# A change to a kernel

A Trainium2 kernel in raw Bass. Each change is traced through the code before it is run; then its result is given, and at the end why.

## The inputs

From the reference program:

~~~python
kernel_name = 'mk_adj_ffn_d4_adj_r2_3319c2'
~~~

The reference program's inputs, by name, type and shape:

~~~text
x: float32 [1354, 128]
adj: float32 [1354, 1354]
L0_gnn_W: float32 [128, 128]
L0_ffn_ln_w: float32 [128]
L0_ffn_ln_b: float32 [128]
L0_ffn_W: float32 [128, 128]
L0_ffn_b: float32 [128]
L1_gnn_W: float32 [128, 128]
L1_gnn_b: float32 [128]
L1_ffn_ln1_w: float32 [128]
L1_ffn_ln2_w: float32 [128]
L1_ffn_wq: float32 [128, 128]
L1_ffn_wk: float32 [64, 128]
L1_ffn_wv: float32 [64, 128]
L1_ffn_wo: float32 [128, 128]
L1_ffn_router_w: float32 [8, 128]
L1_ffn_w1: float32 [8, 341, 128]
L1_ffn_w2: float32 [8, 128, 341]
L1_ffn_w3: float32 [8, 341, 128]
L2_gnn_W: float32 [128]
L2_ffn_router_w1: float32 [128, 64]
L2_ffn_router_b1: float32 [64]
L2_ffn_router_w2: float32 [64, 6]
L2_ffn_router_b2: float32 [6]
L2_ffn_expert_w1: float32 [6, 128, 128]
L2_ffn_expert_b1: float32 [6, 128]
L2_ffn_expert_w2: float32 [6, 128, 128]
L2_ffn_expert_b2: float32 [6, 128]
L2_ffn_expert_w3: float32 [6, 128, 128]
L2_ffn_expert_b3: float32 [6, 128]
L3_gnn_W: float32 [128, 128]
L3_ffn_Wr: float32 [128, 8]
L3_ffn_br: float32 [8]
L3_ffn_W1: float32 [8, 128, 128]
L3_ffn_b1: float32 [8, 128]
L3_ffn_g1: float32 [8, 128]
L3_ffn_be1: float32 [8, 128]
L3_ffn_m1: float32 [8, 128]
L3_ffn_v1: float32 [8, 128]
L3_ffn_W2: float32 [8, 128, 128]
L3_ffn_b2: float32 [8, 128]
L3_ffn_g2: float32 [8, 128]
L3_ffn_be2: float32 [8, 128]
L3_ffn_m2: float32 [8, 128]
L3_ffn_v2: float32 [8, 128]
L3_ffn_Wo: float32 [8, 128, 128]
L3_ffn_bo: float32 [8, 128]
~~~

## The kernel

This version passes the check below. Parts that the changes do not touch are left out, as marked.

~~~python
from contextlib import ExitStack
import numpy as np
import concourse.bass as bass
from concourse import mybir
F32 = mybir.dt.float32
F32R = mybir.dt.float32r
ALU = mybir.AluOpType
ACT = mybir.ActivationFunctionType
AX = mybir.AxisListType
P = 128
T = 1354
NT = -(-T // P)
TP = NT * P
GROUPS = [range(4 * g, min(4 * g + 4, NT)) for g in range(-(-NT // 4))]
NG = len(GROUPS)
WIDTH = [P * len(g) for g in GROUPS]
COLS = [slice(512 * g, 512 * g + WIDTH[g]) for g in range(NG)]
FG = [range(3 * g, min(3 * g + 3, NT)) for g in range(-(-NT // 3))]
NF = len(FG)
FCOLS = [slice(P * g[0], P * (g[-1] + 1)) for g in FG]
EPS_LN = 1e-5
ITERS = 30
HID = 3 * P
# ... lines 24 to 28 left out
HEADS, KV_HEADS, HD = 4, 2, 32
# ... lines 30 to 50 left out
def expert_slots(eng, experts, lag, work, after=None):
# ... lines 52 to 57 left out
        if after and n in after:
# ... lines 59 to 67 left out
def build(nc, d, out, adj_lo_dram):
    ctx = ExitStack()
    with ctx:
        def sb(name, shape, dt=F32):
            return ctx.enter_context(nc.sbuf_tensor(name, shape, dt))
        def sem(name):
            return ctx.enter_context(nc.semaphore(name))
        adj_hi = sb("adj_hi", [P, NT, TP], F32R)
        adj_lo = sb("adj_lo", [P, NT, TP], F32R)
        x = sb("x", [P, TP])
        xn = sb("xn", [P, TP])
        split_hi = sb("split_hi", [P, TP], F32R)
        split_lo = sb("split_lo", [P, TP], F32R)
        R = [sb(f"work{i}", [P, TP]) for i in range(5)]
        ident = sb("ident", [P, P])
        ident_r = sb("ident_r", [P, P], F32R)
        ones = sb("ones", [P, P])
# ... lines 85 to 106 left out
        k_pad = sb("k_pad", [P, 1])
        mxc = sb("mxc", [P, NT * HEADS, NG])
# ... lines 109 to 112 left out
        first = sb("first", [P, NT, 8])
        second = sb("second", [P, NT, 8])
        score = sb("score", [P, NT, 8])
        wgt = sb("wgt", [P, NT, 8])
        descend = sb("descend", [P, 8])
        rt = sb("rt", [P, 6, NT])
        w_raw = R[0][:, 0:2 * HID]
        w_hi = [sb(f"w_hi{i}", [P, 2 * HID], F32R) for i in range(2)]
        w_lo = [sb(f"w_lo{i}", [P, 2 * HID], F32R) for i in range(2)]
# ... lines 122 to 127 stand in the diff
        par3 = sb("par3", [P, 4, 8])
        bn = sb("bn", [P, 10, 8])
        r2_w1 = sb("r2_w1", [P, P])
        r2_hi = sb("r2_hi", [P, P], F32R)
        r2_lo = sb("r2_lo", [P, P], F32R)
        r2_b1 = sb("r2_b1", [P, 1])
        r2_w2 = sb("r2_w2", [P, 8])
        r2_b2 = sb("r2_b2", [P, 8])
        r3_w = sb("r3_w", [P, 8])
# ... lines 137 to 153 left out
        PS = [ctx.enter_context(nc.psum_tensor(f"bank{b}", [P, 512], F32)) for b in range(8)]
# ... lines 155 to 159 left out
        s_adj_out = sem("adj_lo_stored")
# ... lines 161 to 196 left out
        s_tt = sem("operand_transposed")
        s_thi = sem("operand_hi_ready")
        s_tlo = sem("operand_lo_ready")
        s_small2 = sem("small2_loaded")
# ... lines 201 to 208 left out
        s_vc = sem("v_copied")
        s_qr = sem("q_roped")
        s_qh = sem("q_hi_ready")
        s_ql = sem("q_lo_ready")
        s_kr = sem("k_roped")
        s_kh = sem("k_hi_ready")
        s_kl = sem("k_lo_ready")
        s_stack = sem("qk_stacked")
        s_mx = sem("scores_for_max")
        s_mxr = sem("scores_reduced")
        s_m = sem("max_ready")
        s_mt = sem("max_transposed")
        s_mrow = sem("max_rows_placed")
        s_sc = sem("scores_ready")
        s_e = sem("exp_ready")
# ... lines 224 to 229 stand in the diff
        s_lgp = sem("router_product")
        s_lg = sem("logits_shifted")
        s_ex = sem("router_exp")
        s_wgt = sem("expert_weights_ready")
        s_hid = sem("router_hidden_product")
        s_hidc = sem("router_hidden_ready")
        s_m2 = sem("top2_difference")
        s_e2 = sem("top2_exp")
# ... lines 238 to 260 left out
        QS = [adj_lo[:, h, :] for h in range(HEADS)]
        KS = [adj_lo[:, HEADS + v, :] for v in range(KV_HEADS)]
        QH, QL, KHL = (adj_lo[:, HEADS + KV_HEADS + n, :] for n in range(3))
        VA = R[0][:].rearrange("p (t v c) -> p t v c", v=KV_HEADS, c=2 * HD)
# ... lines 265 to 267 left out
        MT = R[4][:, 0:512].rearrange("p (t h c) -> p t h c", h=HEADS, c=HD)
        HB = [[R[1 + j][:, 512 * b:512 * b + 512] for j in range(3)] for b in range(2)]
        SB = [R[4][:, 512 * b:512 * b + 512] for b in range(2)]
        SMALL2 = [(a_w, "a_w"), (a_ln1, "a_ln1"), (a_ln2, "a_ln2"), (a_wo, "a_wo"), (a_router, "a_router"), (mask_f, "mask"),
                  (k_pad, "k_pad"), (descend, "descend"), (par2, "par2"), (bn, "bn"), (r2_w1, "r2_w1"), (r2_b1, "r2_b1"),
                  (r2_w2, "r2_w2"), (r2_b2, "r2_b2"), (r3_w, "r3_w"), (r3_b, "r3_b"), (b3, "b3")]
        def max_pieces(g, h):
            for t in GROUPS[g]:
                for c in range(g + 1):
                    yield t, 512 * c, (512 if c < g else (t - 4 * g + 1) * P), c
# ... lines 278 to 283 stand in the diff
        for g in range(NG):
            for h in range(HEADS):
                ahead = list(max_pieces(g + 1, h)) if g + 1 < NG else []
                steps = list(key_steps(g))
                for n, step in enumerate(steps):
                    schedule.append(("key", g, h, step))
                    take = len(ahead) // (len(steps) - n)
                    schedule += [("max", g + 1, h, piece) for piece in ahead[:take]]
                    ahead = ahead[take:]
                schedule.append(("head", g, h, None))
            if g + 1 < NG:
                schedule.append(("rows", g + 1, 0, None))
        block = ctx.enter_context(nc.Block())
        @block.sync
        def _(sp):
            for t, src in ((ident, "ident"), (f0_wt, "f0_wt"), (f0_lnw, "f0_lnw"), (f0_lnb, "f0_lnb"), (f0_b, "f0_b")):
                sp.dma_start(t[:], d[src]).then_inc(s_small, 16)
            sp.dma_start(x[:].rearrange("p (t c) -> p t c", c=P),
                         d["x"].rearrange("(t p) c -> p t c", p=P)).then_inc(s_x, 16)
            for k in range(NT):
                if k >= 4:
                    sp.wait_ge(s_adj_lo, k - 3)
                sp.dma_start(R[k % 4][:], d["adj_t"][k * P:(k + 1) * P, :]).then_inc(s_adj[k % 4], 16)
            for t, src in ((gnn_w, "gnn_w"), (l1_bias, "l1_bias"), (l2_scale, "l2_scale")):
# ... lines 308 to 332 stand in the diff
            sp.wait_ge(s_adj_out, 16)
            sp.wait_ge(s_tt, 2 * NG)
            moe_up(0)
            sp.wait_ge(s_mlo, 1)
            moe_up(1)
            with sp.Fori(0, E1 // 2 - 1) as i:
                for s in range(2):
                    sp.wait_ge(s_mlo, i * 2 + (s + 2))
                    moe_up(i * 2 + (s + 2))
                    sp.wait_ge(s_my, i * 6 + 3 * (s + 1))
                    moe_down(i * 2 + (s + 2), s)
                    sp.dma_start(adj_lo[:, bass.ds(i * 2 + s, 1), :].bitcast(F32), adj_lo_dram[:, bass.ds(i * 2 + s, 1), :]).then_inc(s_reload, 16)
            sp.dma_start(adj_lo[:, E1 - 2:NT, :].bitcast(F32), adj_lo_dram[:, E1 - 2:NT, :]).then_inc(s_reload, 16)
            for n, experts, src in ((0, E2, "l2_w"), (1, E3, "l3_w")):
                sems = s_exp[n]
                loaded = (sems["even_loaded"], sems["odd_loaded"])
                def load(e, s):
                    sp.dma_start(w2[s].rearrange("p (a n) -> p a n", a=1), d[src][:, bass.ds(e, 1), :]).then_inc(loaded[s], 16)
                if n == 0:
                    sp.wait_ge(s_my, NG * E1)
                else:
                    sp.wait_ge(s_exp[0]["product3"], 3 * E2)
                load(0, 0)
                load(1, 1)
                with sp.Fori(0, experts // 2 - 1) as i:
                    for s in range(2):
                        sp.wait_ge(sems["product3"], i * 6 + 3 * (s + 1))
                        load(i * 2 + (s + 2), s)
        @block.tensor
        def _(pe):
            mm = nc.tensor.matmul
            pe.wait_ge(s_consts, 2)
            for k in range(NT):
                pe.wait_ge(s_adj_hi, k + 1)
                pe.wait_ge(s_adj_lo, k + 1)
                for g in range(NG):
                    mm(PS[g][:, 0:WIDTH[g]], ones_r[:], adj_hi[:, k, COLS[g]], start=(k == 0), stop=False)
                    last = mm(PS[g][:, 0:WIDTH[g]], ones_r[:], adj_lo[:, k, COLS[g]], start=False, stop=(k == NT - 1))
            last.then_inc(s_deg_row, 1)
            pe.wait_ge(s_f0_m, 2)
            mm(PS[7][:, 0:P], mean_w[:], f0_m[:], start=True, stop=True)
            mm(PS[7][:, P:2 * P], f0_lnb_b[:], f0_wt[:], start=True, stop=True).then_inc(s_f0_mm, 1)
            pe.wait_ge(s_deg_sb, 1)
            for t in range(NT):
                last = mm(PS[6][:, t:t + 1], R[4][0:1, t * P:(t + 1) * P], ones[0:1, 0:1], start=True, stop=True)
# ... lines 378 to 397 left out
            def tile_product(k, c, first, end):
                dst = PS[c][:, 0:WIDTH[c]]
                mm(dst, tile(split_hi, k), adj_hi[:, k, COLS[c]], start=first, stop=False)
                mm(dst, tile(split_hi, k), adj_lo[:, k, COLS[c]], start=False, stop=False)
                return mm(dst, tile(split_lo, k), adj_hi[:, k, COLS[c]], start=False, stop=end)
            def self_product(k, stop=False):
                dst = tile(PS[k // 4], k % 4)
                mm(dst, tile(split_hi, k), ident_r[:], start=False, stop=False)
                return mm(dst, tile(split_lo, k), ident_r[:], start=False, stop=stop)
            def mix(q, w):
                for g in range(NG):
                    pe.wait_ge(s_aggt, NG * q + g + 1)
                    for t in GROUPS[g]:
                        dst = tile(PS[3 + g], t % 4)
                        if w is None:
                            last = nc.tensor.transpose(dst, tile(R[1], t), ident[:])
                        else:
                            last = mm(dst, tile(R[1], t), gnn_w[:, w, :], start=True, stop=True)
# ... lines 416 to 420 left out
            def slot(place, count, valid):
                if valid(2):
                    g = place(2)
                    pe.wait_ge(s_h2, count(2))
                    for n, t in enumerate(FG[g]):
                        last = nc.tensor.transpose(tile(PS[g], n), tile(R[0], t), ident[:])
                    last.then_inc(s_tr, 1)
                if valid(1):
                    g = place(1)
                    pe.wait_ge(s_ht, count(1))
                    for n, t in enumerate(FG[g]):
                        last = mm(tile(PS[NF + g], n), tile(R[2], t), f0_m[:], start=True, stop=True)
# ... lines 433 to 436 left out
            def transpose_operand(n):
                for g in range(NG):
# ... lines 439 to 441 left out
                    last.then_inc(s_tt, 1)
            def three(dst, a_hi, a_lo, b_hi, b_lo, start=True, stop=True):
                mm(dst, a_hi, b_hi, start=start, stop=False)
                mm(dst, a_hi, b_lo, start=False, stop=False)
                return mm(dst, a_lo, b_hi, start=False, stop=stop)
            transpose_operand(0)
            pe.wait_ge(s_wlo, 1)
            for g in range(NG):
                pe.wait_ge(s_tlo, NG if g == 1 else g + 1)
                if g == 2:
                    pe.wait_ge(s_kr, 1)
                banks = (0, 1, 2) if g == 1 else (3, 4, 5)
                for n, b in enumerate(banks):
                    w = slice(P * n, P * (n + 1))
                    last = three(PS[b][:, 0:WIDTH[g]], a_whi[:, w], a_wlo[:, w], split_hi[:, COLS[g]], split_lo[:, COLS[g]])
                last.then_inc(s_q, 1)
                if g == 2:
                    pe.wait_ge(s_vc, 1)
                for t in GROUPS[g]:
# ... lines 461 to 469 stand in the diff
                kt, o = step
                pe.wait_ge(s_e, n + 1)
                mm(PS[5 + (g * HEADS + h) % 2][0:2 * HD, o:WIDTH[g]], VA[:, kt, h // 2, :], PT[n % 3][:, 0:WIDTH[g] - o],
                   start=first_key, stop=last_key).then_inc(s_pv, 1)
            for kind, g, h, item in schedule:
                if kind == "max":
                    t, k0, width, c = item
                    if n_max >= 3:
                        pe.wait_ge(s_mxr, n_max - 2)
                    dst = PS[n_max % 3]
                    last = mm(dst[:, 0:width], QS[h][0:96, t * P:(t + 1) * P], KS[h // 2][0:96, k0:k0 + width], start=True, stop=c < g)
                    if c == g:
                        last = mm(dst[:, width - P:width], ident_r[:], mask[:, 0:P], start=False, stop=True)
# ... lines 483 to 488 stand in the diff
                    last.then_inc(s_mt, 1)
                elif kind == "key":
# ... lines 491 to 496 stand in the diff
                    diagonal = kt >= 4 * g
                    last = mm(dst[:, 0:WIDTH[g] - o], KS[h // 2][:, kt * P:(kt + 1) * P], QS[h][:, 512 * g + o:512 * g + WIDTH[g]],
                              start=True, stop=not diagonal)
                    if diagonal:
                        last = mm(dst[:, 0:P], ident_r[:], mask[:, P:2 * P], start=False, stop=True)
                    last.then_inc(s_sc, 1)
                    if kt == 0 and n_head >= 2:
                        pe.wait_ge(s_yl, n_head - 1)
# ... lines 505 to 511 left out
            for g in range(NG):
# ... lines 513 to 515 left out
                for t in GROUPS[g]:
                    last = mm(tile(PS[g], t % 4), tile(YT, t), a_wo[:], start=True, stop=True)
# ... lines 518 to 523 left out
            def moe(unit):
                up, down = unit(0), unit(-1)
                if up:
# ... lines 527 to 529 left out
                    for j in range(3):
                        wait_count(pe, s_mh, up.n * 3 + (j - 1))
                        for b in (0, 2):
                            w = slice(HID * (b // 2) + P * j, HID * (b // 2) + P * (j + 1))
                            last = three(PS[b + (up.parity + j) % 2][:, 0:WIDTH[g]], w_hi[s][:, w], w_lo[s][:, w], split_hi[:, COLS[g]], split_lo[:, COLS[g]])
                        last.then_inc(s_mp, 1)
                if down:
# ... lines 537 to 541 left out
                    for t in GROUPS[g]:
                        for j in range(3):
                            last = mm(tile(PS[4 + down.parity], t % 4), tile(HB[down.parity][j], t % 4), w2[s][:, j * P:(j + 1) * P],
# ... lines 545 to 551 left out
            def bias_slots(n, experts):
                def transposed(g):
# ... lines 554 to 556 left out
                    for t in GROUPS[g]:
                        last = mm(PS[7][0:experts, (t % 4) * P:(t % 4 + 1) * P], wgt[:, t, 0:experts], ident[:], start=True, stop=True)
                    last.then_inc(s_wt, 1)
                def product(g):
# ... lines 561 to 563 left out
                    for t in GROUPS[g]:
                        last = mm(tile(PS[6], t % 4), R[3][0:experts, t * P:(t + 1) * P], b3[0:experts, n, :], start=True, stop=True)
# ... lines 566 to 572 left out
            def expert_layer(n, experts):
                sems = s_exp[n]
                def work(unit):
                    one, two, three_ = unit(0), unit(-1), unit(-2)
                    if one:
                        if one.group == 0:
                            pe.wait_ge(sems["w1_lo"], one.expert + 1)
                        three(PS[one.parity][:, 0:WIDTH[one.group]], w_hi[one.slot][:, 0:P], w_lo[one.slot][:, 0:P],
                              split_hi[:, COLS[one.group]], split_lo[:, COLS[one.group]]).then_inc(sems["product1"], 1)
                    if two:
                        pe.wait_ge(sems["hidden1"], two.n + 1)
                        mm(PS[2 + two.parity][:, 0:WIDTH[two.group]], w2[two.slot][:, P:2 * P], HB[two.parity][0][:, 0:WIDTH[two.group]],
                           start=True, stop=True).then_inc(sems["product2"], 1)
                    if three_:
                        pe.wait_ge(sems["hidden2"], three_.n + 1)
                        wait_count(pe, sems["accumulated"], three_.n - 1)
                        for t in GROUPS[three_.group]:
                            last = mm(tile(PS[4 + three_.parity], t % 4), tile(HB[three_.parity][1], t % 4), w2[three_.slot][:, 2 * P:3 * P],
# ... lines 591 to 597 left out
            for g in range(NG):
                three(PS[3 + g][:, 0:WIDTH[g]], r2_hi[:], r2_lo[:], split_hi[:, COLS[g]], split_lo[:, COLS[g]]).then_inc(s_hid, 1)
            for t in range(NT):
                if t % 4 == 0:
                    pe.wait_ge(s_hidc, t // 4 + 1)
                last = mm(PS[6][:, t * 8:t * 8 + E2], R[1][0:64, t * P:(t + 1) * P], r2_w2[0:64, 0:E2], start=True, stop=True)
# ... lines 604 to 615 left out
        def _(act):
# ... lines 617 to 621 left out
            for k in range(NT):
                act.wait_ge(s_adj[k % 4], 16 * (k // 4 + 1))
                nc.scalar.activation(adj_hi[:, k, :], R[k % 4][:], ACT.Copy).then_inc(s_adj_hi, 1)
            act.wait_ge(s_deg_row, 1)
            for g in range(NG):
                ins = nc.scalar.activation(R[4][0:1, COLS[g]], PS[g][0:1, 0:WIDTH[g]], ACT.Copy)
            ins.then_inc(s_deg_sb, 1)
            def hi_part(n):
                for g in range(NG):
                    act.wait_ge(s_feat, NG * n + g + 1)
                    nc.scalar.activation(split_hi[:, COLS[g]], R[0][:, COLS[g]], ACT.Copy).then_inc(s_hi, 1)
            def copy_aggregate(q):
                for g in range(NG):
                    act.wait_ge(s_agg, NG * q + g + 1)
                    if q == 2:
                        ins = nc.scalar.activation(R[1][:, COLS[g]], PS[g][:, 0:WIDTH[g]], ACT.Identity, scale=l2_scale[:, 0:1])
                    else:
                        ins = nc.scalar.activation(R[1][:, COLS[g]], PS[g][:, 0:WIDTH[g]], ACT.Copy)
                    ins.then_inc(s_aggt, 1)
            hi_part(0)
            copy_aggregate(0)
            for g in range(NG):
                act.wait_ge(s_relu, g + 1)
# ... lines 645 to 650 stand in the diff
                    c = FCOLS[place(3)]
                    act.wait_ge(s_h1, count(3))
                    nc.scalar.activation(R[1][:, c], R[0][:, c], ACT.Sigmoid, scale=1 / GAIN).then_inc(s_sg, 1)
                if valid(4):
                    c = FCOLS[place(4)]
                    act.wait_ge(s_h, count(4))
                    nc.scalar.activation(R[1][:, c], R[0][:, c], ACT.Tanh, scale=1 / GAIN).then_inc(s_t, 1)
                if valid(2):
                    g = place(2)
# ... lines 660 to 665 stand in the diff
                act.wait_ge(s_pre, g + 1)
                nc.scalar.activation(R[2][:, COLS[g]], R[2][:, COLS[g]], ACT.Tanh).then_inc(s_tanh1, 1)
            def squares(n):
                for g in range(NG):
                    if n == 0:
                        act.wait_ge(s_xn, g + 1)
                    else:
                        act.wait_ge(s_x2, g + 1)
                    for t in GROUPS[g]:
                        ins = nc.scalar.activation(tile(R[1], t), tile(xn, t), ACT.Square, accum_out=ssq[:, t:t + 1])
                    ins.then_inc(s_sq3, 1)
            def operand_hi(n):
                for g in range(NG):
                    act.wait_ge(s_tt, NG * n + g + 1)
                    nc.scalar.activation(split_hi[:, COLS[g]], PS[g][:, 0:WIDTH[g]], ACT.Copy).then_inc(s_thi, 1)
            act.wait_ge(s_small2, 16 * len(SMALL2))
            nc.scalar.activation(a_whi[:], a_w[:], ACT.Copy, scale=a_ln1[:, 0:1])
            nc.scalar.activation(a_rhi[:], a_router[:], ACT.Copy, scale=a_ln2[:, 0:1])
            nc.scalar.activation(r2_hi[:], r2_w1[:], ACT.Copy)
# ... lines 685 to 690 stand in the diff
                act.wait_ge(s_kr, g + 1)
                nc.scalar.activation(KHL[0:64, COLS[g]], R[2][0:64, COLS[g]], ACT.Copy).then_inc(s_kh, 1)
                act.wait_ge(s_v, g + 1)
# ... lines 694 to 699 stand in the diff
                act.wait_ge(s_pv, keys_before(g, h) + len(list(key_steps(g))))
                if h == 0 and g > 0:
                    act.wait_ge(s_y, g)
                bank = PS[5 + (g * HEADS + h) % 2]
                nc.scalar.activation(YT[HD * h:HD * (h + 1), COLS[g]], bank[0:HD, 0:WIDTH[g]], ACT.Copy)
                nc.scalar.activation(RL[HD * h:HD * (h + 1), 0:WIDTH[g]], bank[HD:2 * HD, 0:WIDTH[g]], ACT.Copy).then_inc(s_yl, 1)
            for kind, g, h, item in schedule:
                if kind == "head":
# ... lines 708 to 715 stand in the diff
                elif kind == "key":
                    kt, o = item
                    act.wait_ge(s_sc, n_key + 1)
                    if n_key >= 3:
                        act.wait_ge(s_pv, n_key - 2)
                    nc.scalar.activation(PT[n_key % 3][:, 0:WIDTH[g] - o], PS[3 + n_key % 2][:, 0:WIDTH[g] - o], ACT.Exp,
                                         scale=float(HD) ** -0.5).then_inc(s_e, 1)
                    n_key += 1
# ... lines 724 to 732 left out
            def split_moe(s, count):
                act.wait_ge(s_raw, count)
                nc.scalar.activation(w_hi[s][:], w_raw, ACT.Copy, scale=a_ln2[:, 0:1]).then_inc(s_mhi, 1)
            def moe(unit):
# ... lines 737 to 739 left out
                w = WIDTH[up.group]
# ... lines 741 to 752 left out
            def expert_layer(n, experts, after):
                sems = s_exp[n]
                def hidden(layer, u):
                    act.wait_ge(sems[f"product{layer}"], u.n + 1)
                    w = WIDTH[u.group]
# ... lines 758 to 769 left out
            def split_expert(n, s, count):
                sems = s_exp[n]
                act.wait_ge(sems["odd_loaded" if s else "even_loaded"], count)
                nc.scalar.activation(w_hi[s][:, 0:P], w2[s][:, 0:P], ACT.Copy).then_inc(sems["w1_hi"], 1)
            def transposed_weights(n, experts):
                def copy(g):
                    act.wait_ge(s_wt, NG * n + g + 1)
                    nc.scalar.activation(R[3][0:experts, COLS[g]], PS[7][0:experts, 0:WIDTH[g]], ACT.Copy).then_inc(s_wtc, 1)
# ... lines 778 to 780 left out
            for g in range(NG):
                act.wait_ge(s_hid, g + 1)
                nc.scalar.activation(R[1][:, COLS[g]], PS[3 + g][:, 0:WIDTH[g]], ACT.Relu, bias=r2_b1[:, 0:1]).then_inc(s_hidc, 1)
# ... lines 784 to 795 left out
        def _(pool):
# ... lines 797 to 803 left out
            nc.gpsimd.memset(ones[:], 1.0)
            link(nc.gpsimd.memset(mean_w[:], 1 / P))
            nc.gpsimd.memset(f0_lnb_b[:], 1.0).then_inc(s_consts, 1)
            def rstd(n, scale=None):
                for g in range(NG):
                    c = slice(GROUPS[g][0], GROUPS[g][-1] + 1)
# ... lines 810 to 819 left out
                    if isinstance(scale, float):
                        ins = nc.gpsimd.tensor_scalar(rss[:, c], rs[:, c], scale, None, ALU.mult)
                    else:
                        ins = nc.gpsimd.tensor_tensor(rss[:, c], rs[:, c], scale[:, c], ALU.mult)
# ... lines 824 to 826 left out
            for g in range(NG):
                c = slice(GROUPS[g][0], GROUPS[g][-1] + 1)
# ... lines 829 to 832 left out
            def slot(place, count, valid):
                if valid(1):
                    g = place(1)
                    c = slice(FG[g][0], FG[g][-1] + 1)
# ... lines 837 to 842 left out
                    pool.wait_ge(s_t, count(4))
                    nc.gpsimd.tensor_tensor(R[0][:, c], R[0][:, c], R[1][:, c], ALU.add).then_inc(s_h1, 1)
            recurrent_slots(pool, slot)
            rstd(2)
            def rms(n):
                for g in range(NG):
                    c = slice(GROUPS[g][0], GROUPS[g][-1] + 1)
                    pool.wait_ge(s_sq3, NG * n + g + 1)
                    link(nc.gpsimd.tensor_scalar(ssq[:, c], ssq[:, c], 1 / P, EPS_RMS, ALU.mult, ALU.add))
# ... lines 852 to 857 stand in the diff
                nc.gpsimd.tensor_tensor(bn[:, v, :], bn[:, v, :], power[:, 0:8], ALU.pow).then_inc(s_bnr, 1)
            rms(1)
            rstd(4)
            rstd(5)
            rstd(6, sinv)
            rstd(7)
        @block.vector
        def _(dve):
            order = [0]
# ... lines 867 to 873 left out
            def norm_stats(src):
                for g in range(NG):
                    for t in GROUPS[g]:
                        ins = nc.vector.bn_stats(stats[:, t, :], tile(src, t))
# ... lines 878 to 881 left out
            def normalise(dst, n, ready, groups=GROUPS):
                for group in groups:
                    dve.wait_ge(s_rstd, NG * n + group[-1] // 4 + 1)
                    for t in group:
                        ins = nc.vector.tensor_scalar(tile(dst, t), tile(x, t), mv[:, t, 0:1], rss[:, t:t + 1], ALU.subtract, ALU.mult)
                    ins.then_inc(ready, 1)
            def lo_part(n):
                for g in range(NG):
                    dve.wait_ge(s_hi, NG * n + g + 1)
                    nc.vector.tensor_tensor(split_lo[:, COLS[g]], R[0][:, COLS[g]], split_hi[:, COLS[g]].bitcast(F32), ALU.subtract).then_inc(s_lo, 1)
            def operand_lo(n):
                for g in range(NG):
                    dve.wait_ge(s_thi, NG * n + g + 1)
                    nc.vector.tensor_tensor(split_lo[:, COLS[g]], PS[g][:, 0:WIDTH[g]], split_hi[:, COLS[g]].bitcast(F32), ALU.subtract).then_inc(s_tlo, 1)
            def times_rms(n):
                for g in range(NG):
                    dve.wait_ge(s_rms, NG * n + g + 1)
                    for t in GROUPS[g]:
                        ins = nc.vector.tensor_scalar(tile(R[0], t), tile(xn, t), rnorm[:, t:t + 1], None, ALU.mult)
                    ins.then_inc(s_tin, 1)
            def over(small, experts):
                return small.unsqueeze(2).to_broadcast([P, NT, experts])
            def softmax_begin(n, experts, bias):
                dve.wait_ge(s_lgp, n + 1)
                src = PS[6][:, 0:NT * 8].rearrange("p (t e) -> p t e", e=8)[:, :, 0:experts]
                l = lg[:, :, 0:experts]
                if bias is None:
                    link(nc.vector.tensor_copy(l, src))
                else:
                    link(nc.vector.tensor_tensor(l, src, bias[:, 0:experts].unsqueeze(1).to_broadcast([P, NT, experts]), ALU.add))
                link(nc.vector.tensor_reduce(rt[:, 0, :], l, AX.X, ALU.max))
                nc.vector.tensor_tensor(l, l, over(rt[:, 0, :], experts), ALU.subtract).then_inc(s_lg, 1)
            def softmax_end(n, experts):
# ... lines 915 to 918 left out
                link(nc.vector.tensor_tensor(p, p, over(rt[:, 1, :], experts), ALU.mult))
            def best(onehot, src, experts, value):
                sc = score[:, :, 0:experts]
                link(nc.vector.tensor_reduce(rt[:, value, :], src, AX.X, ALU.max))
                link(nc.vector.tensor_tensor(sc, src, over(rt[:, value, :], experts), ALU.is_equal))
                link(nc.vector.tensor_tensor(sc, sc, descend[:, 0:experts].unsqueeze(1).to_broadcast([P, NT, experts]), ALU.mult))
                link(nc.vector.tensor_reduce(rt[:, 0, :], sc, AX.X, ALU.max))
                link(nc.vector.tensor_tensor(onehot, sc, over(rt[:, 0, :], experts), ALU.is_equal))
            def top2(experts):
                f, s2, l, p = (b[:, :, 0:experts] for b in (first, second, lg, probs))
                best(f, p, experts, 2)
                link(nc.vector.scalar_tensor_tensor(l, f, -2.0, p, ALU.mult, ALU.add))
                best(s2, l, experts, 3)
            def accumulate(dst_bank, s, g):
                for t in GROUPS[g]:
                    ins = nc.vector.scalar_tensor_tensor(tile(x, t), tile(dst_bank, t % 4), wcol[s][:, t:t + 1], tile(x, t), ALU.mult, ALU.add)
                return ins
            def later_layers():
                dve.wait_ge(s_small2, 16 * len(SMALL2))
                dve.wait_ge(s_whi, 1)
                nc.vector.scalar_tensor_tensor(a_wlo[:], a_w[:], a_ln1[:, 0:1], a_whi[:].bitcast(F32), ALU.mult, ALU.subtract).then_inc(s_wlo, 1)
                nc.vector.scalar_tensor_tensor(a_rlo[:], a_router[:], a_ln2[:, 0:1], a_rhi[:].bitcast(F32), ALU.mult, ALU.subtract)
# ... lines 941 to 948 left out
                dve.wait_ge(s_adj_out, 16)
                for g in range(NG):
                    bq, br, bk = (0, 1, 2) if g == 1 else (3, 4, 5)
                    w, c = WIDTH[g], COLS[g]
                    dve.wait_ge(s_q, g + 1)
                    nc.vector.tensor_tensor(R[1][:, c], PS[bq][:, 0:w], R[3][:, c], ALU.mult)
                    link(nc.vector.tensor_tensor(R[2][:, c], PS[br][:, 0:w], R[4][:, c], ALU.mult))
                    nc.vector.tensor_tensor(R[1][:, c], R[1][:, c], R[2][:, c], ALU.add).then_inc(s_qr, 1)
                    nc.vector.tensor_tensor(k_scratch[:, 0:w], PS[bk][0:64, 0:w], R[3][0:64, c], ALU.mult)
                    dve.wait_ge(s_qr, g + 1)
                    link(nc.vector.tensor_tensor(R[2][0:64, c], PS[bk][64:128, 0:w], R[4][64:128, c], ALU.mult))
                    nc.vector.tensor_tensor(R[2][0:64, c], R[2][0:64, c], k_scratch[:, 0:w], ALU.add).then_inc(s_kr, 1)
                    dve.wait_ge(s_qh, g + 1)
# ... lines 962 to 971 stand in the diff
                finished = None
                def divide(g):
                    dve.wait_ge(s_yl, HEADS * (g + 1))
                    link(nc.vector.reciprocal(RL[:, 0:WIDTH[g]], RL[:, 0:WIDTH[g]]))
                    nc.vector.tensor_tensor(YT[:, COLS[g]], YT[:, COLS[g]], RL[:, 0:WIDTH[g]], ALU.mult).then_inc(s_y, 1)
                for kind, g, h, item in schedule:
                    if kind == "max":
                        t, k0, width, c = item
                        dve.wait_ge(s_mx, n_max + 1)
                        nc.vector.tensor_reduce(mxc[:, t * HEADS + h, c:c + 1], PS[n_max % 3][:, 0:width], AX.X, ALU.max).then_inc(s_mxr, 1)
                        n_max += 1
                    elif kind == "rows":
                        n = len(GROUPS[g]) * HEADS
                        dve.wait_ge(s_mxr, n_max)
                        link(nc.vector.tensor_reduce(m_neg[:, 0:n], mxc[:, 4 * g * HEADS:4 * g * HEADS + n, 0:g + 1], AX.X, ALU.max))
                        link(nc.vector.tensor_scalar(m_hi[:, 0:n], m_neg[:, 0:n], -1.0, None, ALU.mult))
# ... lines 988 to 990 left out
                        hi3 = m_hi[:, 0:n].bitcast(F32).rearrange("p (t h) -> p t h", h=HEADS)
                        nc.vector.tensor_copy(MT[:, 0:nt, :, 0], hi3)
                        nc.vector.scalar_tensor_tensor(MT[:, 0:nt, :, 1], m_neg[:, 0:n].rearrange("p (t h) -> p t h", h=HEADS), -1.0, hi3,
                                                       ALU.mult, ALU.subtract).then_inc(s_m, 1)
                    elif kind == "key":
                        continue
                    elif h == HEADS - 1:
# ... lines 998 to 1002 left out
                for g in range(NG):
                    dve.wait_ge(s_wo, g + 1)
                    nc.vector.tensor_tensor(xn[:, COLS[g]], xn[:, COLS[g]], PS[g][:, 0:WIDTH[g]], ALU.add).then_inc(s_x2, 1)
# ... lines 1006 to 1009 left out
                def split_moe(s, count):
                    dve.wait_ge(s_mhi, count)
                    nc.vector.scalar_tensor_tensor(w_lo[s][:], w_raw, a_ln2[:, 0:1], w_hi[s][:].bitcast(F32), ALU.mult, ALU.subtract).then_inc(s_mlo, 1)
                def moe(unit):
                    up, down, ahead = unit(0), unit(-1), unit(NG)
                    if up:
                        w = WIDTH[up.group]
                        for j in range(3):
# ... lines 1018 to 1020 left out
                            nc.vector.tensor_tensor(HB[up.parity][j][:, 0:w], SB[b][:, 0:w], PS[2 + b][:, 0:w], ALU.mult).then_inc(s_mh, 1)
# ... lines 1022 to 1030 left out
                def route():
# ... lines 1032 to 1036 left out
                    link(nc.vector.tensor_tensor(wgt[:], first[:], over(rt[:, 2, :], E1), ALU.mult))
                    link(nc.vector.tensor_tensor(second[:], second[:], over(rt[:, 3, :], E1), ALU.mult))
                    link(nc.vector.tensor_tensor(wgt[:], wgt[:], second[:], ALU.add))
                    link(nc.vector.tensor_tensor(wgt[:], wgt[:], over(rt[:, 5, :], E1), ALU.mult))
# ... lines 1041 to 1047 left out
                for g in range(NG):
                    dve.wait_ge(s_mix, 2 * NG + g + 1)
                    ins = nc.vector.tensor_tensor(x[:, COLS[g]], x[:, COLS[g]], PS[3 + g][:, 0:WIDTH[g]], ALU.add)
                ins.then_inc(s_xup, 1)
                dve.wait_ge(s_xup, 1)
                def add_bias_term(n):
                    def add(g):
                        dve.wait_ge(s_exp[n]["accumulated"], g + 2)
                        dve.wait_ge(s_b3, NG * n + g + 1)
                        nc.vector.tensor_tensor(x[:, COLS[g]], x[:, COLS[g]], PS[6][:, 0:WIDTH[g]], ALU.add).then_inc(s_badd, 1)
                        dve.wait_ge(s_badd, NG * n + g + 1)
                    return {3 + g: (lambda g=g: add(g)) for g in range(NG)}
                def split_expert(n, par, e, s):
# ... lines 1061 to 1063 left out
                    nc.vector.tensor_tensor(w_lo[s][:, 0:P], w2[s][:, 0:P], w_hi[s][:, 0:P].bitcast(F32), ALU.subtract).then_inc(sems["w1_lo"], 1)
# ... lines 1065 to 1089 left out
                def weigh_two():
# ... lines 1091 to 1093 left out
                    link(nc.vector.tensor_tensor(rt[:, 5, :], rt[:, 5, :], rt[:, 1, :], ALU.mult))
                    w = wgt[:, :, 0:E2]
                    link(nc.vector.tensor_tensor(w, first[:, :, 0:E2], over(rt[:, 1, :], E2), ALU.mult))
                    link(nc.vector.tensor_tensor(second[:, :, 0:E2], second[:, :, 0:E2], over(rt[:, 5, :], E2), ALU.mult))
# ... lines 1098 to 1103 left out
                for g in range(NG):
                    dve.wait_ge(s_mix, 3 * NG + g + 1)
                    for t in GROUPS[g]:
                        ins = nc.vector.scalar_tensor_tensor(tile(x, t), tile(PS[3 + g], t % 4), sinv[:, t:t + 1], tile(x, t), ALU.mult, ALU.add)
# ... lines 1108 to 1110 left out
                for k in range(2):
                    link(nc.vector.tensor_tensor(par3[:, 2 * k, :], bn[:, 5 * k, :], bn[:, 5 * k + 3, :], ALU.mult))
                    link(nc.vector.tensor_tensor(par3[:, 2 * k + 1, :], bn[:, 5 * k + 4, :], bn[:, 5 * k + 2, :], ALU.subtract))
                    link(nc.vector.tensor_tensor(par3[:, 2 * k + 1, :], par3[:, 2 * k + 1, :], par3[:, 2 * k, :], ALU.mult))
# ... lines 1115 to 1126 left out
            nc.vector.tensor_copy(ones_r[:], ones[:]).then_inc(s_consts, 1)
            dve.wait_ge(s_small, 5 * 16)
            link(nc.vector.tensor_copy(ident_r[:], ident[:]))
            nc.vector.tensor_scalar(f0_m[:], f0_wt[:], f0_lnw[:, 0:1], None, ALU.mult).then_inc(s_f0_m, 1)
            nc.vector.tensor_scalar(f0_lnb_b[:], f0_lnb_b[:], f0_lnb[:, 0:1], None, ALU.mult).then_inc(s_f0_m, 1)
# ... lines 1132 to 1138 left out
            nc.vector.tensor_scalar(f0_m[:], f0_m[:], GAIN, None, ALU.mult)
            nc.vector.tensor_scalar(f0_b[:], f0_b[:], GAIN, None, ALU.mult).then_inc(s_f0_w, 1)
# ... lines 1141 to 1148 left out
            for g in range(NG):
                dve.wait_ge(s_mix, g + 1)
                for t in GROUPS[g]:
                    ins = nc.vector.tensor_scalar(tile(R[2], t), tile(PS[3 + g], t % 4), dinv[:, t:t + 1], 0.0, ALU.mult, ALU.max)
                ins.then_inc(s_relu, 1)
            for g in range(NG):
                dve.wait_ge(s_rnorm, g + 1)
                for t in GROUPS[g]:
                    ins = nc.vector.scalar_tensor_tensor(tile(x, t), tile(R[2], t), rnorm[:, t:t + 1], tile(x, t), ALU.mult, ALU.add)
# ... lines 1158 to 1160 left out
            def slot(place, count, valid):
                if valid(0):
# ... lines 1163 to 1165 left out
                    for m, t in enumerate(FG[g]):
                        ins = nc.vector.scalar_tensor_tensor(tile(R[0], t), tile(PS[NF + g], m), rss[:, t:t + 1], f0_b[:], ALU.mult, ALU.add)
# ... lines 1168 to 1175 left out
                if valid(3):
                    c = FCOLS[place(3)]
                    dve.wait_ge(s_sg, count(3))
                    nc.vector.tensor_tensor(R[0][:, c], R[0][:, c], R[1][:, c], ALU.mult).then_inc(s_h2, 1)
# ... lines 1180 to 1185 left out
            link(nc.vector.scalar_tensor_tensor(x[:], R[0][:], 1 / GAIN, x[:], ALU.mult, ALU.add))
# ... lines 1187 to 1189 left out
            for g in range(NG):
                dve.wait_ge(s_mix, NG + g + 1)
                for t in GROUPS[g]:
                    ins = nc.vector.scalar_tensor_tensor(tile(R[2], t), tile(PS[3 + g], t % 4), rdeg[:, t:t + 1], l1_bias[:], ALU.mult, ALU.add)
                ins.then_inc(s_pre, 1)
            for g in range(NG):
                dve.wait_ge(s_tanh1, g + 1)
                ins = nc.vector.tensor_tensor(x[:, COLS[g]], x[:, COLS[g]], R[2][:, COLS[g]], ALU.add)
# ... lines 1198 to 1201 left out
        def _(sp):
            sp.wait_ge(s_final, 1)
            full = NT - 1
            sp.dma_start(out[0:full * P, :].rearrange("(t p) c -> p t c", p=P),
                         x[:, 0:full * P].rearrange("p (t c) -> p t c", c=P)).then_inc(s_out, 16)
            sp.dma_start(out[full * P:T, :], x[0:T - full * P, full * P:]).then_inc(s_out, 16)
            sp.wait_ge(s_out, 32)
def kernel(**inputs):
    import concourse.bacc as bacc
    from concourse.bass_utils import run_bass_kernel_spmd
    a = {k: np.asarray(v) for k, v in inputs.items()}
    f32 = np.float32
    def rep(v):
        return np.broadcast_to(v, (P,) + v.shape)
    adj_t = np.eye(TP, dtype=f32)
    adj_t[:T, :T] = a["adj"].T
    x_pad = np.zeros((TP, P), f32)
    x_pad[:T] = a["x"]
    arrays = {
        "x": x_pad,
        "adj_t": adj_t,
        "ident": np.eye(P, dtype=f32),
# ... lines 1224 to 1227 left out
        "gnn_w": np.stack([a["L0_gnn_W"], a["L1_gnn_W"], a["L3_gnn_W"].T], axis=1),
# ... lines 1229 to 1231 left out
    inv_freq = 1.0 / 10000.0 ** (np.arange(0, HD, 2, dtype=f32) / HD)
    freqs = np.outer(np.arange(TP, dtype=f32), inv_freq).astype(f32)
    emb = np.concatenate([freqs, freqs], axis=-1)
    sign = np.where(np.arange(HD) < HD // 2, -1, 1).astype(f32)[:, None]
    arrays["cos"] = np.tile(np.cos(emb).T, (P // HD, 1)).astype(f32)
    arrays["sin"] = np.tile(np.sin(emb).T * sign, (P // HD, 1)).astype(f32)
    def rotated(w):
        return w.reshape(-1, 2, HD // 2, P)[:, ::-1].reshape(w.shape)
    wq, wk, wv = a["L1_ffn_wq"], a["L1_ffn_wk"], a["L1_ffn_wv"]
    arrays["a_w"] = np.concatenate([wq, rotated(wq), wk, rotated(wk), wv]).T
    arrays["a_ln1"] = a["L1_ffn_ln1_w"][:, None]
    arrays["a_ln2"] = a["L1_ffn_ln2_w"][:, None]
    arrays["a_wo"] = a["L1_ffn_wo"].T
    arrays["a_router"] = a["L1_ffn_router_w"].T
    later = np.triu(np.ones((P, P), bool), 1)
    arrays["mask"] = np.concatenate([np.where(later, MASKED, 0), np.where(later.T, MASKED, 0)], axis=1).astype(f32)
# ... lines 1248 to 1253 stand in the diff
    w13[:, :, 0, :hid] = a["L1_ffn_w1"].transpose(2, 0, 1)
    w13[:, :, 1, :hid] = a["L1_ffn_w3"].transpose(2, 0, 1)
    arrays["moe_w13"] = w13.reshape(P, E1, 2 * HID)
    down = np.zeros((E1, HID, P), f32)
    down[:, :hid] = a["L1_ffn_w2"].transpose(0, 2, 1)
    arrays["moe_w2"] = down.reshape(E1, 3, P, P).transpose(2, 0, 1, 3).reshape(P, E1, HID)
    def layers3(w1, w2, w3):
        return np.concatenate([w.transpose(1, 0, 2) for w in (w1, w2, w3)], axis=2)
    def columns(v, n=8):
        full = np.zeros((P, n), f32)
        full[:, :v.shape[0]] = v.T
        return full
    arrays["l2_w"] = layers3(a["L2_ffn_expert_w1"], a["L2_ffn_expert_w2"], a["L2_ffn_expert_w3"])
    arrays["l3_w"] = layers3(a["L3_ffn_W1"], a["L3_ffn_W2"], a["L3_ffn_Wo"])
    one = np.ones((P, 8), f32)
    arrays["par2"] = np.stack([one, columns(a["L2_ffn_expert_b1"]), one, columns(a["L2_ffn_expert_b2"])], axis=1)
    arrays["bn"] = np.stack([columns(a["L3_ffn_" + k + n]) for n in "12" for k in ("g", "be", "m", "v", "b")], axis=1)
    rw1 = np.zeros((P, P), f32)
    rw1[:, :64] = a["L2_ffn_router_w1"]
    arrays["r2_w1"] = rw1
    rb1 = np.zeros((P, 1), f32)
    rb1[:64, 0] = a["L2_ffn_router_b1"]
    arrays["r2_b1"] = rb1
    rw2 = np.zeros((P, 8), f32)
    rw2[:64, :E2] = a["L2_ffn_router_w2"]
    arrays["r2_w2"] = rw2
    rb2 = np.zeros(8, f32)
    rb2[:E2] = a["L2_ffn_router_b2"]
    arrays["r2_b2"] = rep(rb2)
    arrays["r3_w"] = a["L3_ffn_Wr"]
    arrays["r3_b"] = rep(a["L3_ffn_br"])
    last_bias = np.zeros((8, 2, P), f32)
    last_bias[:E2, 0] = a["L2_ffn_expert_b3"]
    last_bias[:E3, 1] = a["L3_ffn_bo"]
    arrays["b3"] = last_bias
    nc = bacc.Bacc("TRN2", target_bir_lowering=False, num_devices=1)
    sent, d = {}, {}
    for name, v in arrays.items():
        sent[f"in_{name}"] = np.ascontiguousarray(v)
        d[name] = nc.dram_tensor(f"in_{name}", v.shape, F32, kind="ExternalInput").ap()
    out = nc.dram_tensor("out_x", (T, P), F32, kind="ExternalOutput").ap()
    adj_lo_dram = nc.dram_tensor("adj_lo_store", (P, NT, TP), F32).ap()
# ... lines 1296 to 1298 left out
~~~

## The check

Each version is built for the chip and then run in the instruction-level simulator with its race detector on. The run must end, and the outputs must be finite and agree with the reference within bounds. A version can fail by a data race, a semaphore race, a deadlock, NaN or inf, wrong values, a read of memory that it has not written, or a refusal by the build. The simulator fills memory that was never written with NaN and refuses most reads of bytes that still belong to an earlier tile.

## Change 1, to the kernel above

~~~diff
--- before.py
+++ after.py
@@ -122,6 +122,7 @@
         w2_both = sb("w2_both", [P, 2 * HID])
         w2 = [w2_both[:, HID * i:HID * (i + 1)] for i in range(2)]
         k_scratch = w2_both[0:64, :]
+        select_q, select_k = w_hi[0][:], w_lo[0][:, 0:2 * 96]
         wcol = [sb(f"wcol{i}", [P, NT]) for i in range(2)]
         pcol = [sb(f"pcol{i}", [P, 4]) for i in range(2)]
         par2 = sb("par2", [P, 4, 8])
@@ -224,6 +225,10 @@
         s_pv = sem("pv_done")
         s_y = sem("head_output_ready")
         s_badd = sem("bias_terms_added")
+        s_select = sem("selections_loaded")
+        s_selected = sem("selections_rounded")
+        s_pads = sem("pads_ready")
+        s_st3 = sem("stack_product_ready")
         s_yl = sem("head_sums_copied")
         s_wo = sem("attention_projected")
         s_x2 = sem("attention_residual")
@@ -278,6 +283,8 @@
         def key_steps(g):
             for kt in range(GROUPS[g][-1] + 1):
                 yield kt, max(0, kt - 4 * g) * P
+        def stack_bank(g, n):
+            return ((0, 1, 2, 7) if g < 2 else (3, 4, 5, 7))[(6 * (g % 2) + n) % 4]
         def keys_before(g, h):
             return sum(HEADS * len(list(key_steps(b))) for b in range(g)) + h * len(list(key_steps(g)))
         schedule = [("max", 0, h, piece) for h in range(HEADS) for piece in max_pieces(0, h)] + [("rows", 0, 0, None)]
@@ -308,25 +315,19 @@
                 sp.dma_start(t[:], d[src]).then_inc(s_small, 16)
             for t, src in SMALL2:
                 sp.dma_start(t[:], d[src]).then_inc(s_small2, 16)
+            sp.dma_start(w2_both[:], d["select_q"]).then_inc(s_select, 16)
+            sp.wait_ge(s_selected, 1)
+            sp.dma_start(w2_both[:, 0:2 * 96], d["select_k"]).then_inc(s_select, 16)
             sp.wait_ge(s_adj_lo, NT)
             sp.dma_start(adj_lo_dram, adj_lo[:].bitcast(F32)).then_inc(s_adj_out, 16)
             sp.wait_ge(s_ssq, NG)
             sp.dma_start(R[3][:], d["cos"]).then_inc(s_trig, 16)
             sp.dma_start(R[4][:], d["sin"]).then_inc(s_trig, 16)
-            sp.wait_ge(s_ql, NG)
-            sp.wait_ge(s_kl, NG)
-            for h in range(HEADS):
-                rows = slice(HD * h, HD * (h + 1))
-                for part, src in enumerate((QH, QH, QL)):
-                    sp.dma_start(QS[h][HD * part:HD * (part + 1), :].bitcast(F32), src[rows, :].bitcast(F32)).then_inc(s_stack, 16)
-            for v in range(KV_HEADS):
-                for part, first_row in enumerate((0, 64, 0)):
-                    rows = slice(first_row + HD * v, first_row + HD * (v + 1))
-                    sp.dma_start(KS[v][HD * part:HD * (part + 1), :].bitcast(F32), KHL[rows, :].bitcast(F32)).then_inc(s_stack, 16)
             def moe_up(e):
                 sp.dma_start(w_raw.rearrange("p (a n) -> p a n", a=1), d["moe_w13"][:, bass.ds(e, 1), :]).then_inc(s_raw, 16)
             def moe_down(e, s):
                 sp.dma_start(w2[s].rearrange("p (a n) -> p a n", a=1), d["moe_w2"][:, bass.ds(e, 1), :]).then_inc(s_w2[s], 16)
+            sp.wait_ge(s_kl, NG)
             moe_down(0, 0)
             moe_down(1, 1)
             sp.wait_ge(s_y, NG)
@@ -461,9 +462,26 @@
                     last = three(PS[6 + g % 2][:, (t % 4) * 64:(t % 4 + 1) * 64], tile(split_hi, t), tile(split_lo, t),
                                  a_whi[:, 384:448], a_wlo[:, 384:448])
                 last.then_inc(s_v, 1)
-            pe.wait_ge(s_stack, 18 * 16)
-            pe.wait_ge(s_kr, NG)
-            pe.wait_ge(s_vc, NG)
+            pe.wait_ge(s_selected, 2)
+            pe.wait_ge(s_kr, 2)
+            pe.wait_ge(s_vc, 2)
+            for g in range(NG):
+                pe.wait_ge(s_kr, g + 1)
+                pe.wait_ge(s_ql, g + 1)
+                for n in range(HEADS + KV_HEADS):
+                    if n == HEADS:
+                        pe.wait_ge(s_kl, g + 1)
+                    before = (HEADS + KV_HEADS) * g + n - (4 if g < 2 or n >= 4 else 6)
+                    if before >= 0:
+                        pe.wait_ge(s_stack, before + 1)
+                    dst = PS[stack_bank(g, n)][0:96, 0:WIDTH[g]]
+                    if n < HEADS:
+                        mm(dst, select_q[:, 96 * n:96 * (n + 1)], QH[:, COLS[g]], start=True, stop=False)
+                        last = mm(dst, select_q[:, 96 * (HEADS + n):96 * (HEADS + n + 1)], QL[:, COLS[g]], start=False, stop=True)
+                    else:
+                        last = mm(dst, select_k[:, 96 * (n - HEADS):96 * (n - HEADS + 1)], KHL[:, COLS[g]], start=True, stop=True)
+                    last.then_inc(s_st3, 1)
+            pe.wait_ge(s_stack, 2 * (HEADS + KV_HEADS))
             n_max = n_key = n_head = 0
             pending = []
             def values(n, g, h, step, first_key, last_key):
@@ -483,6 +501,8 @@
                     last.then_inc(s_mx, 1)
                     n_max += 1
                 elif kind == "rows":
+                    if g == 0:
+                        pe.wait_ge(s_stack, NG * (HEADS + KV_HEADS))
                     pe.wait_ge(s_m, g + 1)
                     for t in GROUPS[g]:
                         last = nc.tensor.transpose(tile(PS[7], t % 4), R[4][:, (t % 4) * P:(t % 4 + 1) * P], ident[:])
@@ -491,6 +511,8 @@
                     kt, o = item
                     if kt == 0 and h == 0:
                         pe.wait_ge(s_mrow, g + 1)
+                        pe.wait_ge(s_vc, NG)
+                        pe.wait_ge(s_pads, 1 + KV_HEADS)
                     if n_key >= 2:
                         pe.wait_ge(s_e, n_key - 1)
                     dst = PS[3 + n_key % 2]
@@ -645,6 +667,8 @@
                 for t in GROUPS[g]:
                     ins = nc.scalar.activation(tile(R[3], t), tile(R[2], t), ACT.Square, accum_out=ssq[:, t:t + 1])
                 ins.then_inc(s_ssq, 1)
+            act.wait_ge(s_select, 16)
+            nc.scalar.activation(select_q, w2_both[:], ACT.Copy).then_inc(s_selected, 1)
             nc.scalar.preload_act_table(ACT.Sigmoid)
             def slot(place, count, valid):
                 if valid(3):
@@ -660,6 +684,8 @@
                     act.wait_ge(s_tr, count(2))
                     nc.scalar.activation(R[2][:, FCOLS[g]], PS[g][:, 0:P * len(FG[g])], ACT.Copy).then_inc(s_ht, 1)
             recurrent_slots(act, slot)
+            act.wait_ge(s_select, 32)
+            nc.scalar.activation(select_k, w2_both[:, 0:2 * 96], ACT.Copy).then_inc(s_selected, 1)
             hi_part(1)
             copy_aggregate(1)
             for g in range(NG):
@@ -685,6 +711,11 @@
             nc.scalar.activation(r3_hi[:], r3_w[:], ACT.Copy).then_inc(s_whi, 1)
             squares(0)
             operand_hi(0)
+            def copy_stacks(g):
+                w = WIDTH[g]
+                for n, dst in enumerate(QS + KS):
+                    act.wait_ge(s_st3, (HEADS + KV_HEADS) * g + n + 1)
+                    nc.scalar.activation(dst[0:96, COLS[g]], PS[stack_bank(g, n)][0:96, 0:w], ACT.Copy).then_inc(s_stack, 1)
             for g in range(NG):
                 act.wait_ge(s_qr, g + 1)
                 nc.scalar.activation(QH[:, COLS[g]], R[1][:, COLS[g]], ACT.Copy).then_inc(s_qh, 1)
@@ -694,6 +725,10 @@
                 n = len(GROUPS[g])
                 nc.scalar.activation(VA[:, 4 * g:4 * g + n, :, 0:HD],
                                      PS[6 + g % 2][:, 0:64 * n].rearrange("p (t v c) -> p t v c", v=KV_HEADS, c=HD), ACT.Copy).then_inc(s_vc, 1)
+                if g > 1:
+                    copy_stacks(g - 2)
+            copy_stacks(NG - 2)
+            copy_stacks(NG - 1)
             n_key = 0
             finished = None
             def copy_head(g, h):
@@ -708,8 +743,6 @@
                     finished = (g, h)
                 elif kind == "rows":
                     act.wait_ge(s_mt, g + 1)
-                    if g == 0:
-                        act.wait_ge(s_stack, 18 * 16)
                     for hh in range(HEADS):
                         ins = nc.scalar.activation(QS[hh][96:128, COLS[g]], PS[7][HD * hh:HD * (hh + 1), 0:WIDTH[g]], ACT.Copy)
                     ins.then_inc(s_mrow, 1)
@@ -852,6 +885,15 @@
                     nc.gpsimd.tensor_tensor(rnorm[:, c], ssq[:, c], power[:, c], ALU.pow).then_inc(s_rms, 1)
             rstd(3)
             rms(0)
+            pool.wait_ge(s_tt, NG)
+            nc.gpsimd.memset(VA[:, :, :, HD:2 * HD], 1.0).then_inc(s_pads, 1)
+            pool.wait_ge(s_pads, 1)
+            pool.wait_ge(s_small2, 16 * len(SMALL2))
+            pool.wait_ge(s_adj_out, 16)
+            for v in range(KV_HEADS):
+                nc.gpsimd.tensor_scalar(KS[v][96:128, :], ones[96:128, 0:1].to_broadcast([32, TP]), k_pad[96:128, 0:1], None,
+                                        ALU.mult).then_inc(s_pads, 1)
+                pool.wait_ge(s_pads, v + 2)
             pool.wait_ge(s_small2, 16 * len(SMALL2))
             for v in (3, 8):
                 link(nc.gpsimd.tensor_scalar(bn[:, v, :], bn[:, v, :], EPS_BN, None, ALU.add))
@@ -962,10 +1004,6 @@
                     nc.vector.tensor_tensor(QL[:, c], R[1][:, c], QH[:, c].bitcast(F32), ALU.subtract).then_inc(s_ql, 1)
                     dve.wait_ge(s_kh, g + 1)
                     nc.vector.tensor_tensor(KHL[64:128, c], R[2][0:64, c], KHL[0:64, c].bitcast(F32), ALU.subtract).then_inc(s_kl, 1)
-                for v in range(KV_HEADS):
-                    nc.vector.tensor_scalar(KS[v][96:128, :], ones[96:128, 0:1].to_broadcast([32, TP]), k_pad[96:128, 0:1], None, ALU.mult)
-                dve.wait_ge(s_tt, NG)
-                nc.vector.memset(VA[:, :, :, HD:2 * HD], 1.0)
                 dve.wait_ge(s_kl, NG)
                 link(nc.vector.memset(R[4][:, 0:512], 0.0))
                 n_max = 0
@@ -1248,6 +1286,18 @@
     pad_rows = np.zeros((P, 1), f32)
     pad_rows[96:98] = 1
     arrays["k_pad"] = pad_rows
+    select_q = np.zeros((P, 2 * HEADS, 96), f32)
+    select_k = np.zeros((P, KV_HEADS, 96), f32)
+    lane = np.arange(HD)
+    for h in range(HEADS):
+        select_q[HD * h + lane, h, lane] = 1
+        select_q[HD * h + lane, h, HD + lane] = 1
+        select_q[HD * h + lane, HEADS + h, 2 * HD + lane] = 1
+    for v in range(KV_HEADS):
+        for part, first_row in enumerate((0, 64, 0)):
+            select_k[first_row + HD * v + lane, v, HD * part + lane] = 1
+    arrays["select_q"] = select_q.reshape(P, -1)
+    arrays["select_k"] = select_k.reshape(P, -1)
     arrays["descend"] = rep(np.arange(8, 0, -1).astype(f32))
     hid = a["L1_ffn_w1"].shape[1]
     w13 = np.zeros((P, E1, 2, HID), f32)
~~~

### Trace

1. Hunks in order.
   - `select_q`, `select_k` alias `w_hi[0]` and `w_lo[0][:, 0:192]`.
   - Four semaphores are added: `s_select`, `s_selected`, `s_pads`, `s_st3`.
   - `stack_bank` picks PSUM banks.
   - The sync queue loads the selection matrices through `w2_both`. It loses its 18 stacking DMAs and gains `sp.wait_ge(s_kl, NG)`.
   - TensorE forms the stacks by matmul, 6 per group. It also waits for `s_stack` at 12, for 18 before the first rows transpose, and for `s_vc` and `s_pads` before keys.
   - ScalarE rounds the selections and runs `copy_stacks`. Its wait for 18*16 is gone.
   - GpSimd takes the `VA` memset and the `KS` pad rows from VectorE.
   - The host builds `select_q` [128, 768] and `select_k` [128, 192].

2. Constants: NT = -(-1354 // 128) = 11, TP = 1408, NG = 3, widths 512, 512, 384. HEADS + KV_HEADS = 6, so product index = 6g + n, running 0 to 17. After copying index i, ScalarE has raised `s_stack` to i + 1.

3. Selection loads. `w2_both` is [128, 768] and is loaded to `s_select` = 16. ScalarE waits for 16, copies to `select_q` and raises `s_selected` to 1. The queue waits for that before overwriting columns 0:192, and ScalarE waits for 32 before the second copy. The two loads never fly together, so the skill's warning about two DMAs sharing one semaphore does not bite. TensorE waits for `s_selected` at 2 before either operand is used.

4. Does `k_scratch`, also in `w2_both`, get written before the `select_k` copy has read it? VectorE writes it after `s_q`. That needs `s_tlo`, then `s_thi` from `operand_hi(0)`, which ScalarE issues after the copy on its FIFO. TensorE's own wait for `s_selected` comes later than `s_q`, but this order does not rest on it. The later `moe_down(0, 0)` now waits for `s_kl` at 3, after the last `k_scratch` use. No fault shown here.

5. Products as arithmetic. `select_q[32h + lane, h, lane]` and `[..., 32 + lane]` place QH twice, and the second selector places QL in rows 64:96. For K, first rows 0, 64, 0 pick hi, lo, hi. This equals the removed DMAs' `(QH, QH, QL)` and `(0, 64, 0)`. M = 96, K = 128 and N up to 512 fp32, one bank each. First matmul `start=True`, second `start=False`: legal accumulation.

6. Banks from `stack_bank`.
   - g = 0, tuple (0, 1, 2, 7), offset 0: n = 0..5 gives 0, 1, 2, 7, 0, 1 (indices 0 to 5).
   - g = 1, offset 6: 6%4 = 2, so 2, 7, 0, 1, 2, 7 (indices 6 to 11).
   - g = 2, tuple (3, 4, 5, 7), offset 0: 3, 4, 5, 7, 3, 4 (indices 12 to 17).

7. Is each bank's previous stack copy awaited? The line is `before = (HEADS + KV_HEADS) * g + n - (4 if g < 2 or n >= 4 else 6)`, then `pe.wait_ge(s_stack, before + 1)`.
   - Index 4 (bank 0): before 0, previous user 0. Matches.
   - Index 6 (bank 2): before 2, previous user 2. Matches.
   - Index 7 (bank 7): before 3, previous user 3. Matches.
   - Index 11 (bank 7): before 7, previous user 7. Matches.
   - Indices 12, 13, 14 (banks 3, 4, 5): before 6, 7, 8; no earlier stack product used these banks. Their last users are the g = 2 projections, read by VectorE before `s_kr` = 3, which is awaited.
   - Index 15 (g = 2, n = 3, bank 7): before = 12 + 3 - 6 = 9, so the wait is for `s_stack` at 10. The previous user of bank 7 is index 11, whose copy raises `s_stack` to 12.
   - Index 16 (bank 3): before 12, previous user 12. Matches.

8. Does some other wait order the copy of index 11 before the matmul of index 15? In the g = 2 pass TensorE has met `s_kr` at 3 and `s_ql` at 3; `s_kl` at 3 comes only at n = 4. `s_ql` depends on `s_qh`, which ScalarE raises in its main group loop. ScalarE issues `copy_stacks(0)` at g = 2 after that pass's QH, KHL and VA copies, then `copy_stacks(NG - 2)`, which holds indices 6 to 11. Neither `s_kr` nor `s_ql` can therefore imply the copy of index 11. The later `pe.wait_ge(s_stack, 2 * (HEADS + KV_HEADS))` stands after the whole product loop.

9. What happens in time. ScalarE finishes the copy of index 9 and `s_stack` becomes 10. TensorE's wait at index 15 is then met and it writes `PS[7][0:96, 0:384]` with `start=True`. ScalarE is still to read index 10 from bank 2, then index 11 from `PS[7][0:96, 0:512]` for `KS[1]`. The write and that read touch the same bank and the same three quadrants with no ordering edge. The Trainium skill's PSUM page states that hardware neither arbitrates nor stalls such a pair and that software must guard by bank and quadrant. The data of index 11 may also be replaced before it is read.

10. Other places, briefly. Entry into banks 0, 1, 2 is covered by `s_kr` at 2, and bank 7 by `s_vc` at 2 (V products use `PS[6 + g % 2]`). TensorE's blocking at index 4 does not deadlock: the g = 2 projections and V products precede it in its queue, so ScalarE reaches `copy_stacks(0)`.

11. Schedule entry: max pieces use banks 0, 1, 2, last stacked at indices 8, 9, 10, covered by 12. `pe.wait_ge(s_stack, 18)` guards bank 7 for the rows transpose. `s_pads` reaches 1 + 2 = 3, as keys require. But the first max pieces read only rows 0:96, so the pads are not needed earlier. GpSimd touches only SBUF, and its `KS` writes follow `s_adj_out`.

12. Weighing: one fault stands, the distance of 6 at g = 2, n = 3, where bank 7 needs 4. It lies on the only path through the loop, and no edge orders the pair on any schedule. An overwritten `KS[1]` block would also give wrong values, but the race detector meets the unordered access first. The forecast is a data race on PSUM bank 7 between TensorE's product 15 and ScalarE's copy of product 11.

Verdict before the run: it fails with a data race (chance of passing: 4 in 100).

### Result

The version failed with a data race.

~~~text
PsumBankConflict: PSUM bank conflict (core 0): PE WRITE(bank7) and the earlier Activation READ(bank7) both use PSUM bank 7, partitions 0-31, and nothing orders them: the earlier instruction is Activation instruction #441 and engine PE is only synchronized with Activation instructions through #439.
Prior Instruction I-3307 : ACT Activation wait:S[stack_product_ready]>=12 out=[dt.float32r@adj_lo_set+7552:[[15488, 96], [1, 512]]] in=[dt.float32@bank7_set:[[512, 96], [1, 512]], 0, 1, 0] func=ActivationFunctionType.Copy  update:S[qk_stacked]++1
Current Instruction I-839 :  PE Matmult wait:S[qk_stacked]>=10 out=[dt.float32@bank7_set:[[512, 96], [1, 384]]] in=[dt.float32r@adj_lo_set+9472:[[15488, 128], [1, 384]], dt.float32r@w_hi0_set+288:[[768, 128], [1, 96]]] start_tensor_calc=True stop_tensor_calc=False tile_size=(128, 128) tile_position=(0, 0) 
~~~

## Trying a fix

Steps 7 to 9 found this fault. The PE write waiting for `s_stack` at 10 is product 15. Activation instruction #441, which waits for `s_st3` at 12, reads product 11 from bank 7; PE is synchronized only through #439, the copy of product 9. Product 15 needs distance 4.

~~~diff
--- before.py
+++ after.py
@@ -472,5 +472,5 @@
                     if n == HEADS:
                         pe.wait_ge(s_kl, g + 1)
-                    before = (HEADS + KV_HEADS) * g + n - (4 if g < 2 or n >= 4 else 6)
+                    before = (HEADS + KV_HEADS) * g + n - (4 if g < 2 or n >= 3 else 6)
                     if before >= 0:
                         pe.wait_ge(s_stack, before + 1)
~~~

At g = 2, n = 3 the wait becomes `s_stack` at 12, so the copy of product 11 has ended before bank 7 is written. Products 0 to 11 precede it in TensorE's queue, so ScalarE can reach 12 without a deadlock. The other indices keep their waits. What remains is a second fault hidden behind the first, perhaps in the moved pad writes or the reused weight buffers; those orders look covered. Chance of passing: 90 in 100.

The patched version passed the check.

The passing run confirms that `s_stack` at 12 orders the write of product 15 after the copy of product 11; the patched version was not run on a chip. The patch cures the fault and keeps the whole change. It gives up only the overlap of product 15 with the copies of products 10 and 11. The printed lines show no other index whose bank lacks its wait.

## Why change 1 failed

The deciding rule is in the message and on the PSUM page of the Trainium skill: two engines on one bank and quadrant must be ordered by software, and the hardware does not stall. Before the change the stacks were formed by DMAs between SBUF rows, which use no PSUM bank, and TensorE waited for all of them (`pe.wait_ge(s_stack, 18 * 16)`) before its first max piece. The result on a chip would be harmed if the two overlap, by an error and wrong data in `KS[1]`, and also if product 15 is written wholly before the copy reads, by wrong data alone; not run on one.

The trace in hindsight. Step 7 decided it by recomputing the wait for index 15 against the previous user of its bank; step 8 then removed the other candidate edges. Step 1 is inexact in saying that the sync queue gains `sp.wait_ge(s_kl, NG)`: the diff moves that wait from before the stacking DMAs to before `moe_down(0, 0)`, and drops the one on `s_ql`. The wrong `KS[1]` data named in step 12 follows from the same fault, so the patched version removes it too. Its passing run also agrees, on the simulator only, with the closures in steps 3, 4, 10 and 11 on selection loads, bank entry, deadlock and schedule entry.

To carry over. When products rotate through PSUM banks with a tuple that changes between groups, list the previous user of each bank for every index and compare it with the semaphore value awaited, especially at the first bank shared across the change of tuple.
